# A change to a kernel

A Trainium2 kernel in raw Bass. Each change is traced through the code before it is run; then its result is given, and at the end why.

## The inputs

The reference program's inputs, by name, type and shape:

~~~text
L0_attn_x: float32 [1, 2048, 128]
L0_attn_Wq: float32 [16, 128, 64]
L0_attn_Wk: float32 [16, 128, 64]
L0_attn_Wv: float32 [16, 128, 64]
L0_attn_Wp: float32 [1024, 128]
L0_attn_bp: float32 [128]
L0_attn_rel_table: float32 [33, 16]
L0_ffn_w_gate: float32 [352, 128]
L0_ffn_w_up: float32 [352, 128]
L0_ffn_w_down: float32 [128, 352]
~~~

## The kernel

This version passes the check below. Parts that the changes do not touch are left out, as marked.

~~~python
from contextlib import ExitStack
import concourse.bass as bass
from concourse import mybir
F32 = mybir.dt.float32
F16 = mybir.dt.float16
BF16 = mybir.dt.bfloat16
I32 = mybir.dt.int32
ALU = mybir.AluOpType
ACT = mybir.ActivationFunctionType
AX = mybir.AxisListType
RMAX = bass.bass_isa.ReduceOp.max
P = 128
T = 2048
C = 128
H = 16
D = 64
I = 352
BLOCK = 16
MAX_REL = 16
NT = T // P
NC4 = T // 512
NCH = T // 256
BAND = P + MAX_REL
VW = 2 * D + 2
BIG = 2.0 ** 100
EPS = 1e-5
GROUPS = []
# ... lines 28 to 31 left out
NG = len(GROUPS)
LAST_GROUP = [max(g for g in range(NG) if GROUPS[g][0] == c) for c in range(NCH)]
def group_columns(g):
    _, tiles = GROUPS[g]
    return tiles[-1][1] + tiles[-1][2]
def band_regions(g):
    c, tiles = GROUPS[g]
    out = []
    for j, col, _ in tiles:
        if j == 2 * c:
            out.append((col, BAND, 0))
        if j == 2 * c + 1:
            out.append((col, P, 0))
        if j == 2 * c - 1:
            out.append((col, MAX_REL, P))
    return out
BANDED = [g for g in range(NG) if band_regions(g)]
N_BAND = sum(len(band_regions(g)) for g in range(NG))
def bands_through(g):
    return sum(len(band_regions(x)) for x in range(g + 1))
def max_items():
    pieces = [(i, n) for i in range(NT) for n in range((i + 1) // 4)]
    items = []
    for a, b in zip(pieces[::2], pieces[1::2]):
        items.append(([(a[0], 512 * a[1], 512, 0), (b[0], 512 * b[1], 512, 512)], [4 * a[0] + a[1], 4 * b[0] + b[1]]))
    for tiles, keys, pitch in (((2, 6), 384, 512), ((10, 14), 384, 512), ((1, 5, 9, 13), 256, 256), ((0, 4, 8, 12), 128, 128)):
        items.append(([(i, 512 * ((i + 1) // 4), keys, pitch * n) for n, i in enumerate(tiles)],
                      [4 * i + (i + 1) // 4 for i in tiles]))
    return items
MAX_ITEMS = max_items()
NM = len(MAX_ITEMS)
MAX_SLOT = {}
_n = 0
for _s in range(3, 17):
    for _k in range(2 if _s >= 13 else 1):
        MAX_SLOT.setdefault(_s, []).append(_n)
        _n += 1
assert _n == NM
PROJ_SLOT = {0: [0], 1: [1], 2: [2], 3: [3]}
MB_SLOT = {17: [0], 18: [1], 19: [2, 3]}
M16_SLOT = 16
LAG = 3
POOL_LO = {g for g in range(NG) if g in (2, 4, 6, 9, 12, 14, 17)}
def lows_through(g, pool):
    return sum(1 for x in range(g + 1) if (x in POOL_LO) == pool)
def misc_events(u, heads=10 ** 9):
    h, s = divmod(u, NG)
    prep = h + 1 < heads
    hh, g = divmod(u - LAG - 1, NG)
    tr = [("tr", hh, LAST_GROUP.index(g))] if g in LAST_GROUP and hh % 2 == 1 and hh > 0 else []
    mbs = [("mb", h + 1, c) for c in MB_SLOT.get(s, []) if prep]
    proj = [("proj", h + 1, c) for c in PROJ_SLOT.get(s, []) if prep]
    return (tr + proj) if proj else mbs[:1] + tr + mbs[1:]
def event_before(u, n, heads):
    if n:
        return misc_events(u, heads)[n - 1]
    u -= 1
    while not misc_events(u, heads):
        u -= 1
    return misc_events(u, heads)[-1]
def layer_kernel(nc, x, wq, wk, wv, wp, bp, rel_table, w_gate, w_up, w_down, out):
    band_dram = nc.dram_tensor("band_scratch", (2, H, P * (BAND + 1)), F32, kind="Internal").ap()
    with ExitStack() as ctx:
        def sb(name, shape, dt=F32):
            return ctx.enter_context(nc.sbuf_tensor(name, shape, dt))
        def pb(name, cols):
            return ctx.enter_context(nc.psum_tensor(name, [P, cols], F32))
        def sem(name):
            return ctx.enter_context(nc.semaphore(name))
        st = [pb("scoresT0", 1024), pb("scoresT1", 1024)]
        mx = pb("max_scores", 1024)
        ov = pb("out_acc", 512)
        misc = pb("misc", 512)
# ... lines 105 to 112 left out
        t_hi = sb("qk_hi", [P, T], F16)
        t_lo = sb("qk_lo", [P, T], F16)
        ops = sb("score_operands", [P, 8, T], F16)
        ma = [ops[:, p, :] for p in (0, 1)]
        sa = [ops[:, 2 + p, :] for p in (0, 1)]
        mb = [ops[:, 4 + p, :] for p in (0, 1)]
        sc = [ops[:, 6 + p, :] for p in (0, 1)]
        pr = sb("probs", [P, 4, 1024])
        pp = sb("probs_parts", [P, 8, 1024], F16)
        ph = [pp[:, b, :] for b in range(4)]
        pl = [pp[:, 4 + b, :] for b in range(4)]
        on = sb("out_pair", [P, NT, P])
        mxp = sb("max_parts", [P, NT, 4])
        mxt = sb("max_tiles", [P, NT])
        m16 = sb("max16", [P, NT], F16)
        rden = sb("rden", [P, 2])
        id32 = sb("id32", [P, P])
# ... lines 130 to 152 left out
        e_scale = k8[:, 1:2]
# ... lines 154 to 163 left out
        def ot(pair):
            v = vo[:].rearrange("p (q two) n -> p q (two n)", two=2)
            return v[:, bass.ds(pair, 1), 0:T].rearrange("p q n -> p (q n)")
        x_in, w_in, wv_in, t_in, small_in = sem("x_in"), sem("w_in"), sem("wv_in"), sem("t_in"), sem("small_in")
        consts = sem("consts")
# ... lines 169 to 171 left out
        bmax_ready, bfac_ready = sem("bmax_ready"), sem("bfac_ready")
        v_ready, v_hi, v_lo = sem("v_ready"), sem("v_hi"), sem("v_lo")
        wquant, wt_ready, wt_done = sem("wquant"), sem("wt_ready"), sem("wt_done")
# ... lines 175 to 177 left out
        proj_ready, qk_hi, qk_lo = sem("proj_ready"), sem("qk_hi_done"), sem("qk_lo_done")
        shuf = [sem(f"shuffled{c}") for c in range(NC4)]
        mx_filled, mx_reduced, m16_ready = sem("mx_filled"), sem("mx_reduced"), sem("m16_ready")
        mxt_ready = sem("mxt_ready")
        mb_ready, mb_done = sem("mb_ready"), sem("mb_done")
        st_ready, exp_done, hi_done = sem("st_ready"), sem("exp_done"), sem("hi_done")
        band_done, lo_dve, lo_pool = sem("band_done"), sem("lo_dve"), sem("lo_pool")
        pv_done, rden_ready, norm_done = sem("pv_done"), sem("rden_ready"), sem("norm_done")
        tr_ready, tr_done = sem("tr_ready"), sem("tr_done")
# ... lines 187 to 193 left out
        def at(i, h, per, k):
            return i * (2 * per) + (h * per + k)
        def held(eng, value):
            if not isinstance(value, int):
                eng.compute_val(value)
            return value
        def load_w(sp, i, h):
            p = h % 2
            for n, w in enumerate((wq, wk)):
                src = w[bass.ds(i * 2 + h, 1), :, :].rearrange("o c d -> (o c) d")
                sp.dma_start(wqk[p][:, D * n:D * n + D], src).then_inc(w_loaded[p], 16)
        def shuffle(sp, i, h):
            p = h % 2
            parts = [held(sp, at(i, h, NC4, c + 1)) for c in range(NC4)]
            free = held(sp, at(i, h - 1, NG, 1)) if h else 0
            for c in range(NC4):
                cols = slice(512 * c, 512 * c + 512)
                sp.wait_ge(qk_lo, parts[c])
                if h:
                    sp.wait_ge(st_ready, free)
                for dst, src in ((ma[p][0:D], t_hi[0:D]), (ma[p][D:P], t_hi[0:D]), (sa[p][0:D], t_hi[D:P]),
                                 (sa[p][D:P], t_lo[D:P]), (mb[p][0:D], t_lo[0:D]), (sc[p][0:D], t_hi[D:P])):
                    sp.dma_start(dst[:, cols], src[:, cols]).then_inc(shuf[c], 16)
        def load_v(sp, i, h):
            p = h % 2
            if h >= 1:
                sp.wait_ge(pv_done, at(i, h - 1, NG, 1))
            src = v16[:, bass.ds(i * 2 + h, 1), :, :].rearrange("p o t w -> p (o t w)")
            sp.dma_start(vs[p][:, :], src).then_inc(v_loaded[p], 16)
        def misc_free(pe, i, event):
            kind, h, c = event
            if kind == "proj":
                pe.wait_ge(qk_lo, at(i, h, NC4, c + 1))
            elif kind == "mb":
                pe.wait_ge(mb_done, at(i, h, NC4, c + 1))
            else:
                pe.wait_ge(tr_done, i * NCH + ((h - 1) // 2 * NCH + c + 1))
        def project(pe, i, h, c):
            p = h % 2
            pe.wait_ge(w_loaded[p], i * 32 + (h // 2 + 1) * 32)
            pe.matmul(misc[:, 0:512], wqk[p][:], xt[:, 512 * c:512 * c + 512], start=True, stop=True).then_inc(proj_ready, 1)
        def max_fill(pe, i, h, n):
            p = h % 2
            segs, _ = MAX_ITEMS[n]
            for c in range(max(t for t, _, _, _ in segs) // 4 + 1):
                pe.wait_ge(shuf[c], i * 192 + 96 * (h + 1))
            if h or n:
                pe.wait_ge(mx_reduced, at(i, h, NM, n))
            for t, key, keys, col in segs:
                end = (t + 1) * P
                own = key <= t * P < key + keys
                beside = not own and key <= t * P - MAX_REL < key + keys
                last = pe.matmul(mx[:, col:col + keys], ma[p][:, t * P:t * P + P], sa[p][:, key:key + keys],
                                 start=True, stop=not (own or beside))
                if own:
                    a = max(key, t * P - MAX_REL) if t else 0
                    b0 = a - (t * P - MAX_REL)
                    last = pe.matmul(mx[:, col + a - key:col + end - key], idb[:],
                                     bias_max[:, bass.ds(i * 2 + h, 1), b0:BAND].rearrange("p o n -> p (o n)"),
                                     start=False, stop=True)
                if beside:
                    a = t * P - MAX_REL
                    last = pe.matmul(mx[:, col + a - key:col + keys], idb[:],
                                     bias_max[:, bass.ds(i * 2 + h, 1), 0:MAX_REL].rearrange("p o n -> p (o n)"),
                                     start=False, stop=True)
            last.then_inc(mx_filled, 1)
        def spread_max(pe, i, h, c):
            pe.wait_ge(m16_ready, at(i, h, 1, 1))
            for n in range(4):
                t = 4 * c + n
                last = pe.matmul(misc[:, P * n:P * n + P], m16[:, t:t + 1].to_broadcast([P, P]), id16[:],
                                 start=True, stop=True)
            last.then_inc(mb_ready, 1)
        def scores(pe, i, h, g):
            p, b = h % 2, g % 2
            c, tiles = GROUPS[g]
            if h or g >= 2:
                pe.wait_ge(exp_done, at(i, h, NG, g - 1))
            for n in range(c // 2 + 1):
                pe.wait_ge(shuf[n], i * 192 + 96 * (h + 1))
            pe.wait_ge(mb_done, at(i, h, NC4, c // 2 + 1))
            for j, col, w in tiles:
                q0 = 256 * c + 256 - w
                diagonal = j >= 2 * c
                o = st[b][:, col:col + w]
                keys = slice(j * P, j * P + P)
                pe.matmul(o, sa[p][:, keys], ma[p][:, q0:q0 + w], start=True, stop=False)
                last = pe.matmul(o, sc[p][:, keys], mb[p][:, q0:q0 + w], start=False, stop=not diagonal)
                if diagonal:
                    last = pe.matmul(st[b][:, col:col + P], idb[:], mask_t[:], start=False, stop=True)
            last.then_inc(st_ready, 1)
        def weigh(pe, i, h, g):
            p, b = h % 2, g % 4
            c, tiles = GROUPS[g]
            first = g == 0 or GROUPS[g - 1][0] != c
            if first:
                pe.wait_ge(v_loaded[p], i * 16 + (h // 2 + 1) * 16)
                if h or c:
                    pe.wait_ge(norm_done, at(i, h, NCH, c))
            pe.wait_ge(hi_done, at(i, h, NG, g + 1))
            if g in POOL_LO:
                pe.wait_ge(lo_pool, at(i, h, lows_through(NG - 1, True), lows_through(g, True)))
            else:
                pe.wait_ge(lo_dve, at(i, h, lows_through(NG - 1, False), lows_through(g, False)))
            start = first
            for j, col, w in tiles:
                v_hi1 = vs[p][:, j * VW:j * VW + D + 1]
                v_low = vs[p][:, j * VW + D + 1:j * VW + 2 * D + 1]
                for n in range(w // P):
                    a = n + 2 - w // P
                    o = ov[:, a * (D + 1):a * (D + 1) + D + 1]
                    end = j == 2 * c + a
                    pe.matmul(o, ph[b][:, col + P * n:col + P * n + P], v_hi1, start=start, stop=False,
                              skip_group_check=True)
                    start = False
                    pe.matmul(o, pl[b][:, col + P * n:col + P * n + P], v_hi1, start=False, stop=end,
                              skip_group_check=True)
                    last = pe.matmul(o[:, 0:D], ph[b][:, col + P * n:col + P * n + P], v_low, start=False, stop=end,
                                     skip_group_check=True)
            last.then_inc(pv_done, 1)
        def turn_out(pe, i, h, c):
            pe.wait_ge(norm_done, at(i, h, NCH, c + 1))
            for n in range(2):
                last = pe.transpose(misc[:, P * n:P * n + P], on[:, 2 * c + n, :], id32[:])
            last.then_inc(tr_ready, 1)
        def qk_high(act, i, h, c):
            act.wait_ge(proj_ready, at(i, h, NC4, c + 1))
            if h:
                act.wait_ge(shuf[c], i * 192 + 96 * h)
            act.activation(t_hi[:, 512 * c:512 * c + 512], misc[:, 0:512], ACT.Copy, scale=s_q).then_inc(qk_hi, 1)
        def keep_max(act, i, h, c):
            act.wait_ge(mb_ready, at(i, h, NC4, c + 1))
            if h:
                act.wait_ge(st_ready, at(i, h - 1, NG, 1))
            act.activation(mb[h % 2][D:P, 512 * c:512 * c + 512], misc[D:P, 0:512], ACT.Copy).then_inc(mb_done, 1)
        def keep_out(act, i, h, c):
            act.wait_ge(tr_ready, i * NCH + ((h - 1) // 2 * NCH + c + 1))
            act.activation(ot(i + (h - 1) // 2)[:, 256 * c:256 * c + 256], misc[:, 0:256], ACT.Copy).then_inc(tr_done, 1)
        def exps(act, i, h, g):
            act.wait_ge(st_ready, at(i, h, NG, g + 1))
            if h or g >= 4:
                act.wait_ge(pv_done, at(i, h, NG, g - 3))
            n = group_columns(g)
            act.activation(pr[:, g % 4, 0:n], st[g % 2][:, 0:n], ACT.Exp, scale=e_scale).then_inc(exp_done, 1)
        def prob_high(act, i, h, g):
            act.wait_ge(exp_done, at(i, h, NG, g + 1))
            if g in BANDED:
                act.wait_ge(band_done, at(i, h, N_BAND, bands_through(g)))
            n = group_columns(g)
            act.activation(ph[g % 4][:, 0:n], pr[:, g % 4, 0:n], ACT.Copy).then_inc(hi_done, 1)
        def band(pool, i, h, g):
            if g not in BANDED:
                return
            probs = held(pool, at(i, h, NG, g + 1))
            for col, w, b0 in band_regions(g):
                o = pr[:, g % 4, col:col + w]
                f = bias_factor[:, bass.ds(i * 2 + h, 1), b0:b0 + w].rearrange("p o n -> p (o n)")
                pool.wait_ge(bfac_ready, 1)
                pool.wait_ge(exp_done, probs)
                pool.tensor_tensor(o, o, f, ALU.mult).then_inc(band_done, 1)
        def prob_low(eng, i, h, g, done):
            eng.wait_ge(hi_done, at(i, h, NG, g + 1))
            n = group_columns(g)
            eng.tensor_tensor(pl[g % 4][:, 0:n], pr[:, g % 4, 0:n], ph[g % 4][:, 0:n], ALU.subtract).then_inc(done, 1)
        def qk_low(v, i, h, c):
            v.wait_ge(qk_hi, at(i, h, NC4, c + 1))
            cols = slice(512 * c, 512 * c + 512)
            v.scalar_tensor_tensor(t_lo[:, cols], misc[:, 0:512], s_q, t_hi[:, cols], ALU.mult, ALU.subtract)\
                .then_inc(qk_lo, 1)
        def max_reduce(v, i, h, n):
            segs, outs = MAX_ITEMS[n]
            v.wait_ge(mx_filled, at(i, h, NM, n + 1))
            keys, pitch = segs[0][2], segs[1][3]
            src = mx[:, 0:pitch * len(segs)].rearrange("p (s k) -> p s k", k=pitch)[:, :, 0:keys]
            flat = mxp[:].rearrange("p t n -> p (t n)")
            v.tensor_reduce(flat[:, outs[0]:outs[-1] + 1:outs[1] - outs[0]], src, AX.X, ALU.max).then_inc(mx_reduced, 1)
        def max_combine(v, i, h):
            v.wait_ge(mx_reduced, at(i, h, NM, NM))
            v.tensor_reduce(mxt[:], mxp[:], AX.X, ALU.max).then_inc(mxt_ready, 1)
            v.wait_ge(mxt_ready, at(i, h, 1, 1))
            if h:
                v.wait_ge(mb_ready, at(i, h, NC4, 0))
            v.tensor_scalar(m16[:], mxt[:], 2.0 ** -21, None, ALU.mult).then_inc(m16_ready, 1)
        def normalise(v, i, h, c):
            v.wait_ge(pv_done, at(i, h, NG, LAST_GROUP[c] + 1))
            o = ov[:, 0:2 * (D + 1)].rearrange("p (a d) -> p a d", a=2)
            if h or c:
                v.wait_ge(norm_done, at(i, h, NCH, c))
            v.reciprocal(rden[:].rearrange("p (a o) -> p a o", o=1), o[:, :, D:D + 1]).then_inc(rden_ready, 1)
            v.wait_ge(rden_ready, at(i, h, NCH, c + 1))
            if h >= 2:
                v.wait_ge(tr_ready, i * NCH + ((h - 2) // 2 * NCH + c + 1))
            v.scalar_tensor_tensor(on[:, 2 * c:2 * c + 2, D * (h % 2):D * (h % 2) + D], o[:, :, 0:D], un_v,
                                   rden[:].rearrange("p (a o) -> p a o", o=1).to_broadcast([P, 2, D]),
                                   ALU.mult, ALU.mult).then_inc(norm_done, 1)
        def lagged(u, lag):
            return divmod(u - lag, NG)
        def slot(engine, eng, i, u, begin=0, end=10 ** 9):
            h, s = divmod(u, NG)
            heads = -(-end // NG)
            here = u < end
            prep = here and h + 1 < heads
            old = lambda lag: begin <= u - lag < end
            events = [(n, e) for n, e in enumerate(misc_events(u, heads)) if e[0] != "tr" or old(LAG + 1)]
            items = MAX_SLOT.get(s, []) if prep else []
            if engine == "pe":
                def use_misc(n, e):
                    misc_free(eng, i, event_before(u, n, heads))
                    {"proj": project, "mb": spread_max, "tr": turn_out}[e[0]](eng, i, e[1], e[2])
                if here:
                    scores(eng, i, h, s)
                early = [(n, e) for n, e in events if (e[0], e[2]) != ("mb", 3)]
                for n, e in early:
                    use_misc(n, e)
                for n in items[:1]:
                    max_fill(eng, i, h + 1, n)
                if old(LAG):
                    weigh(eng, i, *lagged(u, LAG))
                for n in items[1:]:
                    max_fill(eng, i, h + 1, n)
                for n, e in events[len(early):]:
                    use_misc(n, e)
            elif engine == "act":
                if here:
                    exps(eng, i, h, s)
                projected = [e for _, e in events if e[0] == "proj"]
                if projected:
                    for _, e in events:
                        if e[0] == "tr":
                            keep_out(eng, i, e[1], e[2])
                for e in projected:
                    qk_high(eng, i, e[1], e[2])
                if old(1):
                    prob_high(eng, i, *lagged(u, 1))
                for _, e in events:
                    if e[0] == "mb":
                        keep_max(eng, i, e[1], e[2])
                    if e[0] == "tr" and not projected:
                        keep_out(eng, i, e[1], e[2])
            elif engine == "pool":
                if here:
                    band(eng, i, h, s)
                if old(1) and (u - 1) % NG in POOL_LO:
                    prob_low(eng, i, *lagged(u, 1), lo_pool)
            elif engine == "dve":
                if prep:
                    for c in PROJ_SLOT.get(s, []):
                        qk_low(eng, i, h + 1, c)
                for n in items[:1]:
                    max_reduce(eng, i, h + 1, n)
                if old(2) and (u - 2) % NG not in POOL_LO:
                    prob_low(eng, i, *lagged(u, 2), lo_dve)
# ... lines 446 to 449 left out
                for n in items[1:]:
                    max_reduce(eng, i, h + 1, n)
                if prep and s == M16_SLOT:
                    max_combine(eng, i, h + 1)
        def steps(engine, eng):
            for u in range(LAG + 1):
                slot(engine, eng, 0, u)
            with eng.Fori(0, H // 2 - 1) as i:
                for u in range(LAG + 1, LAG + 1 + 2 * NG):
                    slot(engine, eng, i, u)
            for u in range(LAG + 1, 2 * NG + LAG + 1):
                slot(engine, eng, H // 2 - 1, u, begin=0, end=2 * NG)
        def fp4(v, src, dst, a, b, n, link):
            nb = n // BLOCK
            blocks = lambda t: t[:, 0:n].rearrange("p (b e) -> p b e", e=BLOCK)
            wide = lambda t: t[:, 0:nb].rearrange("p (b o) -> p b o", o=1).to_broadcast([P, nb, BLOCK])
            link(v.tensor_reduce(amax[:, 0:nb], blocks(src), AX.X, ALU.max, apply_absolute_value=True))
            link(v.tensor_scalar(qscale[:, 0:nb], amax[:, 0:nb], 1.0 / 6.0, 1e-12, ALU.mult, ALU.max))
            link(v.reciprocal(amax[:, 0:nb], qscale[:, 0:nb]))
            link(v.tensor_scalar(qinv[:, 0:nb], amax[:, 0:nb], 1.0 - 2.0 ** -22, None, ALU.mult))
            link(v.tensor_tensor(blocks(a), blocks(src), wide(qinv), ALU.mult))
            link(v.tensor_scalar(b[:, 0:n].bitcast(I32), a[:, 0:n].bitcast(I32), 0x7F800000, None, ALU.bitwise_and))
            link(v.tensor_scalar(b[:, 0:n], b[:, 0:n], 1.0, 1.5 * 2.0 ** 22, ALU.max, ALU.mult))
            link(v.tensor_tensor(a[:, 0:n], a[:, 0:n], b[:, 0:n], ALU.add))
            link(v.tensor_tensor(a[:, 0:n], a[:, 0:n], b[:, 0:n], ALU.subtract))
            return lambda: v.tensor_tensor(blocks(dst), blocks(a), wide(qscale), ALU.mult)
# ... lines 476 to 478 left out
        def _(sp):
# ... lines 480 to 497 left out
            sp.dma_start(pf[:, 0:H * BAND].rearrange("p (h c) -> p h c", h=H),
                         tiles[1].rearrange("h p c -> p h c")).then_inc(band_in, 16)
            shuffle(sp, 0, 0)
            sp.wait_ge(v_lo, 2 * NT)
            load_v(sp, 0, 0)
            with sp.Fori(0, H // 2 - 1) as i:
                for h in (1, 2):
                    shuffle(sp, i, h)
                    load_v(sp, i, h)
                    sp.wait_ge(proj_ready, at(i, h, NC4, 0))
                    load_w(sp, i, h + 1)
            shuffle(sp, H // 2 - 1, 1)
            load_v(sp, H // 2 - 1, 1)
# ... lines 511 to 556 left out
        CONSTS_1 = 18
        @block.scalar
        def _(act):
# ... lines 560 to 582 left out
            for n in range(4):
                act.wait_ge(wt_ready, min(n, 2) + 1)
                src, dst = ((st[0][:, 0:I], wgu[:, 0:I]), (st[1][:, 0:I], wgu[:, I:2 * I]),
                            (mx[:, 0:2 * C], wd[:, 0:2, :].rearrange("p k c -> p (k c)")),
                            (mx[0:rest, 2 * C:3 * C], wd[0:rest, 2, :]))[n]
                act.activation(dst, src, ACT.Copy).then_inc(wt_done, 1)
            for c in range(NC4):
                qk_high(act, 0, 0, c)
            for c in range(NC4):
                if c == 0:
                    act.wait_ge(v_ready, 2 * NT)
                keep_max(act, 0, 0, c)
# ... lines 595 to 614 left out
        def _(pe):
# ... lines 616 to 647 left out
            for c in range(NC4):
                if c:
                    misc_free(pe, 0, ("proj", 0, c - 1))
                project(pe, 0, 0, c)
            pe.wait_ge(wt_done, 4)
            pe.wait_ge(bmax_ready, 1)
            pe.wait_ge(consts, CONSTS_1 + 2)
            for n in range(NM):
                max_fill(pe, 0, 0, n)
            for c in range(NC4):
                misc_free(pe, 0, ("mb", 0, c - 1) if c else ("proj", 0, NC4 - 1))
                spread_max(pe, 0, 0, c)
            steps("pe", pe)
            pe.wait_ge(exp_done, H * NG)
            pe.wait_ge(tr_done, H // 2 * NCH)
            pe.wait_ge(norm_done, H * NCH)
            with pe.Fori(0, NC4) as q:
                for k in range(H // 2):
# ... lines 666 to 700 left out
        def _(v):
            n_links = [0]
            def link(ins):
                n_links[0] += 1
                ins.then_inc(dve, 1)
                v.wait_ge(dve, n_links[0])
# ... lines 707 to 761 left out
            for n in range(NM):
                max_reduce(v, 0, 0, n)
            max_combine(v, 0, 0)
            steps("dve", v)
            v.wait_ge(tr_done, H // 2 * NCH)
            v.wait_ge(pv_done, H * NG)
            base = n_links[0]
            def ln_stats(q, k, tlink):
                for t in range(4):
                    tlink(v.bn_stats(bn[:, t, :], res[:, C * t:C * t + C]))
                v.memset(rstd[:], 0.0).then_inc(rstd_free, 1)
                for t in range(4):
                    v.bn_aggr(mv[:, t, :], bn[:, t, :]).then_inc(mv_rd, 1)
                v.wait_ge(mv_rd, q * 8 + 4 * k)
                v.wait_ge(rstd_free, q * 2 + k)
                tlink(v.tensor_copy(rstd[:], mv[:, :, 0]))
                tlink(v.tensor_scalar(mv[:, :, 1], mv[:, :, 1], EPS, None, ALU.add))
                tlink(v.reciprocal(mv[:, :, 0], mv[:, :, 1]))
                tlink(v.tensor_copy(mv[:, :, 1], rstd[:]))
                v.sem_inc(var_rd, 1)
                v.wait_ge(std_rd, q * 2 + k)
            def ln_apply(dst, tlink):
                for t in range(4):
                    tlink(v.tensor_scalar(dst[:, C * t:C * t + C], res[:, C * t:C * t + C], mv[:, t, 1:2],
                                          rstd[:, t:t + 1], ALU.subtract, ALU.mult))
            TAIL_LINKS = 2 * (8 + 4) + 2 + 2 * FP4_LINKS
            with v.Fori(0, NC4) as q:
                count = [0]
                def tlink(ins):
                    count[0] += 1
                    ins.then_inc(dve, 1)
                    v.wait_ge(dve, q * TAIL_LINKS + (base + count[0]))
# ... lines 794 to 816 left out
_INS = ['L0_attn_x', 'L0_attn_Wq', 'L0_attn_Wk', 'L0_attn_Wv', 'L0_attn_Wp', 'L0_attn_bp', 'L0_attn_rel_table',
        'L0_ffn_w_gate', 'L0_ffn_w_up', 'L0_ffn_w_down']
_OUTS = [((1, T, C), 'float32')]
def kernel(**inputs):
# ... lines 821 to 826 left out
    for name in _INS:
        a = _np.ascontiguousarray(inputs[name])
        arrays[f"in_{name}_dram"] = a
        args.append(nc.dram_tensor(f"in_{name}_dram", a.shape, _mybir.dt.from_np(a.dtype), kind="ExternalInput").ap())
    for i, (shape, dtype) in enumerate(_OUTS):
        dt = _mybir.dt.from_np(_np.dtype(dtype))
        args.append(nc.dram_tensor(f"out_{i}_dram", shape, dt, kind="ExternalOutput").ap())
# ... lines 834 to 838 left out
~~~

## The check

Each version is built for the chip and then run in the instruction-level simulator with its race detector on. The run must end, and the outputs must be finite and agree with the reference within bounds. A version can fail by a data race, a semaphore race, a deadlock, NaN or inf, wrong values, a read of memory that it has not written, or a refusal by the build. The simulator fills memory that was never written with NaN and refuses most reads of bytes that still belong to an earlier tile.

## Change 1, to the kernel above

~~~diff
--- before.py
+++ after.py
@@ -49,46 +49,48 @@
 N_BAND = sum(len(band_regions(g)) for g in range(NG))
 def bands_through(g):
     return sum(len(band_regions(x)) for x in range(g + 1))
-def max_items():
-    pieces = [(i, n) for i in range(NT) for n in range((i + 1) // 4)]
+def max_items(tiles):
+    pieces = [(i, n) for i in tiles for n in range((i + 1) // 4)]
     items = []
     for a, b in zip(pieces[::2], pieces[1::2]):
         items.append(([(a[0], 512 * a[1], 512, 0), (b[0], 512 * b[1], 512, 512)], [4 * a[0] + a[1], 4 * b[0] + b[1]]))
-    for tiles, keys, pitch in (((2, 6), 384, 512), ((10, 14), 384, 512), ((1, 5, 9, 13), 256, 256), ((0, 4, 8, 12), 128, 128)):
-        items.append(([(i, 512 * ((i + 1) // 4), keys, pitch * n) for n, i in enumerate(tiles)],
-                      [4 * i + (i + 1) // 4 for i in tiles]))
+    for keys, pitch in ((384, 512), (256, 256), (128, 128)):
+        pair = [i for i in tiles if (i + 1) % 4 == keys // P]
+        items.append(([(i, 512 * ((i + 1) // 4), keys, pitch * n) for n, i in enumerate(pair)],
+                      [4 * i + (i + 1) // 4 for i in pair]))
     return items
-MAX_ITEMS = max_items()
+NM0 = len(max_items(range(NT // 2)))
+MAX_ITEMS = max_items(range(NT // 2)) + max_items(range(NT // 2, NT))
 NM = len(MAX_ITEMS)
-MAX_SLOT = {}
-_n = 0
-for _s in range(3, 17):
-    for _k in range(2 if _s >= 13 else 1):
-        MAX_SLOT.setdefault(_s, []).append(_n)
-        _n += 1
-assert _n == NM
-PROJ_SLOT = {0: [0], 1: [1], 2: [2], 3: [3]}
-MB_SLOT = {17: [0], 18: [1], 19: [2, 3]}
-M16_SLOT = 16
-LAG = 3
-POOL_LO = {g for g in range(NG) if g in (2, 4, 6, 9, 12, 14, 17)}
-def lows_through(g, pool):
-    return sum(1 for x in range(g + 1) if (x in POOL_LO) == pool)
-def misc_events(u, heads=10 ** 9):
+assert NM == NG
+HI_LAG, LO_LAG, LAG = 2, 3, 4
+NR = 5
+MAX_AT = 2
+PEEL = 6
+PRE_ITEMS = NM - MAX_AT
+POOL_LO = {g for g in range(NG) if g in (1, 3, 5, 7, 9, 11, 13, 15, 16, 17, 19)}
+DVE_HI = {g for g in range(NG) if g in (2, 4, 8, 12, 14, 16, 18)}
+def through(g, kind):
+    return sum(1 for x in range(g + 1) if x in kind)
+ACT_HI = {g for g in range(NG) if g not in DVE_HI}
+DVE_LO = {g for g in range(NG) if g not in POOL_LO}
+BANK_USES = {1: ("proj", 1, 3), 3: ("mb", 0, 2), 5: ("mb", 0, 3), 9: ("mb", 1, 0), 11: ("mb", 1, 1),
+             14: ("proj", 2, 0), 17: ("proj", 2, 1), 19: ("proj", 2, 2)}
+ODD_USES = {7: ("tr", 0, 0), 12: ("tr", 0, 1), 16: ("tr", 0, 2)}
+EVEN_USES = {4: ("tr", -1, 3)}
+FIRST_USES = [("proj", 0, c) for c in range(NC4)] + [("mb", 0, 0), ("mb", 0, 1)] + [("proj", 1, c) for c in range(3)]
+def bank_use(u, heads=10 ** 9):
     h, s = divmod(u, NG)
-    prep = h + 1 < heads
-    hh, g = divmod(u - LAG - 1, NG)
-    tr = [("tr", hh, LAST_GROUP.index(g))] if g in LAST_GROUP and hh % 2 == 1 and hh > 0 else []
-    mbs = [("mb", h + 1, c) for c in MB_SLOT.get(s, []) if prep]
-    proj = [("proj", h + 1, c) for c in PROJ_SLOT.get(s, []) if prep]
-    return (tr + proj) if proj else mbs[:1] + tr + mbs[1:]
-def event_before(u, n, heads):
-    if n:
-        return misc_events(u, heads)[n - 1]
+    kind, dh, c = {**BANK_USES, **(ODD_USES if h % 2 else EVEN_USES)}.get(s, (None, 0, 0))
+    hh = h + dh
+    if kind is None or hh < 0 or hh >= heads:
+        return None
+    return kind, hh, c
+def use_before(u, heads):
     u -= 1
-    while not misc_events(u, heads):
+    while u >= 0 and not bank_use(u, heads):
         u -= 1
-    return misc_events(u, heads)[-1]
+    return bank_use(u, heads) if u >= 0 else FIRST_USES[-1]
 def layer_kernel(nc, x, wq, wk, wv, wp, bp, rel_table, w_gate, w_up, w_down, out):
     band_dram = nc.dram_tensor("band_scratch", (2, H, P * (BAND + 1)), F32, kind="Internal").ap()
     with ExitStack() as ctx:
@@ -117,7 +119,7 @@
         sa = [ops[:, 2 + p, :] for p in (0, 1)]
         mb = [ops[:, 4 + p, :] for p in (0, 1)]
         sc = [ops[:, 6 + p, :] for p in (0, 1)]
-        pr = sb("probs", [P, 4, 1024])
+        pr = sb("probs", [P, NR, 1024])
         pp = sb("probs_parts", [P, 8, 1024], F16)
         ph = [pp[:, b, :] for b in range(4)]
         pl = [pp[:, 4 + b, :] for b in range(4)]
@@ -176,11 +178,11 @@
         w_loaded = [sem("w_loaded0"), sem("w_loaded1")]
         v_loaded = [sem("v_loaded0"), sem("v_loaded1")]
         proj_ready, qk_hi, qk_lo = sem("proj_ready"), sem("qk_hi_done"), sem("qk_lo_done")
-        shuf = [sem(f"shuffled{c}") for c in range(NC4)]
+        shuf = [sem(f"shuffled{c}") for c in range(2)]
         mx_filled, mx_reduced, m16_ready = sem("mx_filled"), sem("mx_reduced"), sem("m16_ready")
         mxt_ready = sem("mxt_ready")
         mb_ready, mb_done = sem("mb_ready"), sem("mb_done")
-        st_ready, exp_done, hi_done = sem("st_ready"), sem("exp_done"), sem("hi_done")
+        st_ready, exp_done, hi_act, hi_dve = sem("st_ready"), sem("exp_done"), sem("hi_act"), sem("hi_dve")
         band_done, lo_dve, lo_pool = sem("band_done"), sem("lo_dve"), sem("lo_pool")
         pv_done, rden_ready, norm_done = sem("pv_done"), sem("rden_ready"), sem("norm_done")
         tr_ready, tr_done = sem("tr_ready"), sem("tr_done")
@@ -202,24 +204,33 @@
             for n, w in enumerate((wq, wk)):
                 src = w[bass.ds(i * 2 + h, 1), :, :].rearrange("o c d -> (o c) d")
                 sp.dma_start(wqk[p][:, D * n:D * n + D], src).then_inc(w_loaded[p], 16)
-        def shuffle(sp, i, h):
+        def shuffle(sp, i, h, half):
             p = h % 2
-            parts = [held(sp, at(i, h, NC4, c + 1)) for c in range(NC4)]
-            free = held(sp, at(i, h - 1, NG, 1)) if h else 0
-            for c in range(NC4):
-                cols = slice(512 * c, 512 * c + 512)
-                sp.wait_ge(qk_lo, parts[c])
-                if h:
-                    sp.wait_ge(st_ready, free)
-                for dst, src in ((ma[p][0:D], t_hi[0:D]), (ma[p][D:P], t_hi[0:D]), (sa[p][0:D], t_hi[D:P]),
-                                 (sa[p][D:P], t_lo[D:P]), (mb[p][0:D], t_lo[0:D]), (sc[p][0:D], t_hi[D:P])):
-                    sp.dma_start(dst[:, cols], src[:, cols]).then_inc(shuf[c], 16)
+            parts = held(sp, at(i, h, NC4, 2 * half + 2))
+            free = held(sp, at(i, h - 1, NG, 0)) if h >= 2 else 0
+            cols = slice(1024 * half, 1024 * half + 1024)
+            sp.wait_ge(qk_lo, parts)
+            if h >= 2:
+                sp.wait_ge(st_ready, free)
+            both = ops[0:D, 2 + p:8:4, cols]
+            sp.dma_start(both, t_hi[D:P, cols].rearrange("p (o n) -> p o n", o=1).to_broadcast([D, 2, 1024]))\
+                .then_inc(shuf[half], 16)
+            for dst, src in ((ma[p][0:D], t_hi[0:D]), (ma[p][D:P], t_hi[0:D]), (sa[p][D:P], t_lo[D:P]),
+                             (mb[p][0:D], t_lo[0:D])):
+                sp.dma_start(dst[:, cols], src[:, cols]).then_inc(shuf[half], 16)
         def load_v(sp, i, h):
             p = h % 2
-            if h >= 1:
-                sp.wait_ge(pv_done, at(i, h - 1, NG, 1))
+            if h >= 2:
+                sp.wait_ge(pv_done, at(i, h - 1, NG, 0))
             src = v16[:, bass.ds(i * 2 + h, 1), :, :].rearrange("p o t w -> p (o t w)")
             sp.dma_start(vs[p][:, :], src).then_inc(v_loaded[p], 16)
+        def fetch(sp, i, h, more=True):
+            shuffle(sp, i, h, 0)
+            if more:
+                sp.wait_ge(proj_ready, at(i, h - 1, NC4, NC4))
+                load_w(sp, i, h + 1)
+            shuffle(sp, i, h, 1)
+            load_v(sp, i, h)
         def misc_free(pe, i, event):
             kind, h, c = event
             if kind == "proj":
@@ -227,7 +238,7 @@
             elif kind == "mb":
                 pe.wait_ge(mb_done, at(i, h, NC4, c + 1))
             else:
-                pe.wait_ge(tr_done, i * NCH + ((h - 1) // 2 * NCH + c + 1))
+                pe.wait_ge(tr_done, i * NC4 + ((h - 1) // 2 * NC4 + c + 1))
         def project(pe, i, h, c):
             p = h % 2
             pe.wait_ge(w_loaded[p], i * 32 + (h // 2 + 1) * 32)
@@ -235,8 +246,7 @@
         def max_fill(pe, i, h, n):
             p = h % 2
             segs, _ = MAX_ITEMS[n]
-            for c in range(max(t for t, _, _, _ in segs) // 4 + 1):
-                pe.wait_ge(shuf[c], i * 192 + 96 * (h + 1))
+            pe.wait_ge(shuf[0 if n < NM0 else 1], i * 160 + 80 * (h + 1))
             if h or n:
                 pe.wait_ge(mx_reduced, at(i, h, NM, n))
             for t, key, keys, col in segs:
@@ -258,7 +268,7 @@
                                      start=False, stop=True)
             last.then_inc(mx_filled, 1)
         def spread_max(pe, i, h, c):
-            pe.wait_ge(m16_ready, at(i, h, 1, 1))
+            pe.wait_ge(m16_ready, at(i, h, 2, c // 2 + 1))
             for n in range(4):
                 t = 4 * c + n
                 last = pe.matmul(misc[:, P * n:P * n + P], m16[:, t:t + 1].to_broadcast([P, P]), id16[:],
@@ -269,8 +279,6 @@
             c, tiles = GROUPS[g]
             if h or g >= 2:
                 pe.wait_ge(exp_done, at(i, h, NG, g - 1))
-            for n in range(c // 2 + 1):
-                pe.wait_ge(shuf[n], i * 192 + 96 * (h + 1))
             pe.wait_ge(mb_done, at(i, h, NC4, c // 2 + 1))
             for j, col, w in tiles:
                 q0 = 256 * c + 256 - w
@@ -290,11 +298,8 @@
                 pe.wait_ge(v_loaded[p], i * 16 + (h // 2 + 1) * 16)
                 if h or c:
                     pe.wait_ge(norm_done, at(i, h, NCH, c))
-            pe.wait_ge(hi_done, at(i, h, NG, g + 1))
-            if g in POOL_LO:
-                pe.wait_ge(lo_pool, at(i, h, lows_through(NG - 1, True), lows_through(g, True)))
-            else:
-                pe.wait_ge(lo_dve, at(i, h, lows_through(NG - 1, False), lows_through(g, False)))
+            kind, done = (POOL_LO, lo_pool) if g in POOL_LO else (DVE_LO, lo_dve)
+            pe.wait_ge(done, at(i, h, len(kind), through(g, kind)))
             start = first
             for j, col, w in tiles:
                 v_hi1 = vs[p][:, j * VW:j * VW + D + 1]
@@ -312,14 +317,14 @@
                                      skip_group_check=True)
             last.then_inc(pv_done, 1)
         def turn_out(pe, i, h, c):
-            pe.wait_ge(norm_done, at(i, h, NCH, c + 1))
-            for n in range(2):
-                last = pe.transpose(misc[:, P * n:P * n + P], on[:, 2 * c + n, :], id32[:])
+            pe.wait_ge(norm_done, at(i, h, NCH, 2 * c + 2))
+            for n in range(4):
+                last = pe.transpose(misc[:, P * n:P * n + P], on[:, 4 * c + n, :], id32[:])
             last.then_inc(tr_ready, 1)
         def qk_high(act, i, h, c):
             act.wait_ge(proj_ready, at(i, h, NC4, c + 1))
             if h:
-                act.wait_ge(shuf[c], i * 192 + 96 * h)
+                act.wait_ge(shuf[c // 2], i * 160 + 80 * h)
             act.activation(t_hi[:, 512 * c:512 * c + 512], misc[:, 0:512], ACT.Copy, scale=s_q).then_inc(qk_hi, 1)
         def keep_max(act, i, h, c):
             act.wait_ge(mb_ready, at(i, h, NC4, c + 1))
@@ -327,34 +332,38 @@
                 act.wait_ge(st_ready, at(i, h - 1, NG, 1))
             act.activation(mb[h % 2][D:P, 512 * c:512 * c + 512], misc[D:P, 0:512], ACT.Copy).then_inc(mb_done, 1)
         def keep_out(act, i, h, c):
-            act.wait_ge(tr_ready, i * NCH + ((h - 1) // 2 * NCH + c + 1))
-            act.activation(ot(i + (h - 1) // 2)[:, 256 * c:256 * c + 256], misc[:, 0:256], ACT.Copy).then_inc(tr_done, 1)
+            act.wait_ge(tr_ready, i * NC4 + ((h - 1) // 2 * NC4 + c + 1))
+            act.activation(ot(i + (h - 1) // 2)[:, 512 * c:512 * c + 512], misc[:, 0:512], ACT.Copy).then_inc(tr_done, 1)
         def exps(act, i, h, g):
             act.wait_ge(st_ready, at(i, h, NG, g + 1))
-            if h or g >= 4:
-                act.wait_ge(pv_done, at(i, h, NG, g - 3))
+            if h or g >= NR:
+                act.wait_ge(pv_done, at(i, h, NG, g - NR + 1))
             n = group_columns(g)
-            act.activation(pr[:, g % 4, 0:n], st[g % 2][:, 0:n], ACT.Exp, scale=e_scale).then_inc(exp_done, 1)
-        def prob_high(act, i, h, g):
-            act.wait_ge(exp_done, at(i, h, NG, g + 1))
+            act.activation(pr[:, g % NR, 0:n], st[g % 2][:, 0:n], ACT.Exp, scale=e_scale).then_inc(exp_done, 1)
+        def prob_high(eng, i, h, g):
+            eng.wait_ge(exp_done, at(i, h, NG, g + 1))
             if g in BANDED:
-                act.wait_ge(band_done, at(i, h, N_BAND, bands_through(g)))
+                eng.wait_ge(band_done, at(i, h, N_BAND, bands_through(g)))
             n = group_columns(g)
-            act.activation(ph[g % 4][:, 0:n], pr[:, g % 4, 0:n], ACT.Copy).then_inc(hi_done, 1)
+            if g in DVE_HI:
+                eng.tensor_copy(ph[g % 4][:, 0:n], pr[:, g % NR, 0:n]).then_inc(hi_dve, 1)
+            else:
+                eng.activation(ph[g % 4][:, 0:n], pr[:, g % NR, 0:n], ACT.Copy).then_inc(hi_act, 1)
         def band(pool, i, h, g):
             if g not in BANDED:
                 return
             probs = held(pool, at(i, h, NG, g + 1))
             for col, w, b0 in band_regions(g):
-                o = pr[:, g % 4, col:col + w]
+                o = pr[:, g % NR, col:col + w]
                 f = bias_factor[:, bass.ds(i * 2 + h, 1), b0:b0 + w].rearrange("p o n -> p (o n)")
                 pool.wait_ge(bfac_ready, 1)
                 pool.wait_ge(exp_done, probs)
                 pool.tensor_tensor(o, o, f, ALU.mult).then_inc(band_done, 1)
         def prob_low(eng, i, h, g, done):
-            eng.wait_ge(hi_done, at(i, h, NG, g + 1))
+            kind, hi = (DVE_HI, hi_dve) if g in DVE_HI else (ACT_HI, hi_act)
+            eng.wait_ge(hi, at(i, h, len(kind), through(g, kind)))
             n = group_columns(g)
-            eng.tensor_tensor(pl[g % 4][:, 0:n], pr[:, g % 4, 0:n], ph[g % 4][:, 0:n], ALU.subtract).then_inc(done, 1)
+            eng.tensor_tensor(pl[g % 4][:, 0:n], pr[:, g % NR, 0:n], ph[g % 4][:, 0:n], ALU.subtract).then_inc(done, 1)
         def qk_low(v, i, h, c):
             v.wait_ge(qk_hi, at(i, h, NC4, c + 1))
             cols = slice(512 * c, 512 * c + 512)
@@ -367,13 +376,14 @@
             src = mx[:, 0:pitch * len(segs)].rearrange("p (s k) -> p s k", k=pitch)[:, :, 0:keys]
             flat = mxp[:].rearrange("p t n -> p (t n)")
             v.tensor_reduce(flat[:, outs[0]:outs[-1] + 1:outs[1] - outs[0]], src, AX.X, ALU.max).then_inc(mx_reduced, 1)
-        def max_combine(v, i, h):
-            v.wait_ge(mx_reduced, at(i, h, NM, NM))
-            v.tensor_reduce(mxt[:], mxp[:], AX.X, ALU.max).then_inc(mxt_ready, 1)
-            v.wait_ge(mxt_ready, at(i, h, 1, 1))
+        def max_combine(v, i, h, half):
+            rows = slice(NT // 2 * half, NT // 2 * half + NT // 2)
+            v.wait_ge(mx_reduced, at(i, h, NM, NM if half else NM0))
+            v.tensor_reduce(mxt[:, rows], mxp[:, rows, :], AX.X, ALU.max).then_inc(mxt_ready, 1)
+            v.wait_ge(mxt_ready, at(i, h, 2, half + 1))
             if h:
-                v.wait_ge(mb_ready, at(i, h, NC4, 0))
-            v.tensor_scalar(m16[:], mxt[:], 2.0 ** -21, None, ALU.mult).then_inc(m16_ready, 1)
+                v.wait_ge(mb_ready, at(i, h - 1, NC4, 2 * half + 2))
+            v.tensor_scalar(m16[:, rows], mxt[:, rows], 2.0 ** -21, None, ALU.mult).then_inc(m16_ready, 1)
         def normalise(v, i, h, c):
             v.wait_ge(pv_done, at(i, h, NG, LAST_GROUP[c] + 1))
             o = ov[:, 0:2 * (D + 1)].rearrange("p (a d) -> p a d", a=2)
@@ -382,7 +392,7 @@
             v.reciprocal(rden[:].rearrange("p (a o) -> p a o", o=1), o[:, :, D:D + 1]).then_inc(rden_ready, 1)
             v.wait_ge(rden_ready, at(i, h, NCH, c + 1))
             if h >= 2:
-                v.wait_ge(tr_ready, i * NCH + ((h - 2) // 2 * NCH + c + 1))
+                v.wait_ge(tr_ready, i * NC4 + ((h - 2) // 2 * NC4 + c // 2 + 1))
             v.scalar_tensor_tensor(on[:, 2 * c:2 * c + 2, D * (h % 2):D * (h % 2) + D], o[:, :, 0:D], un_v,
                                    rden[:].rearrange("p (a o) -> p a o", o=1).to_broadcast([P, 2, D]),
                                    ALU.mult, ALU.mult).then_inc(norm_done, 1)
@@ -390,74 +400,57 @@
             return divmod(u - lag, NG)
         def slot(engine, eng, i, u, begin=0, end=10 ** 9):
             h, s = divmod(u, NG)
-            heads = -(-end // NG)
+            heads = end // NG
             here = u < end
-            prep = here and h + 1 < heads
             old = lambda lag: begin <= u - lag < end
-            events = [(n, e) for n, e in enumerate(misc_events(u, heads)) if e[0] != "tr" or old(LAG + 1)]
-            items = MAX_SLOT.get(s, []) if prep else []
+            use = bank_use(u, heads)
+            item = (s - MAX_AT) % NM
+            hm = h if s < MAX_AT else h + 1
+            has_item = hm < heads
             if engine == "pe":
-                def use_misc(n, e):
-                    misc_free(eng, i, event_before(u, n, heads))
-                    {"proj": project, "mb": spread_max, "tr": turn_out}[e[0]](eng, i, e[1], e[2])
                 if here:
                     scores(eng, i, h, s)
-                early = [(n, e) for n, e in events if (e[0], e[2]) != ("mb", 3)]
-                for n, e in early:
-                    use_misc(n, e)
-                for n in items[:1]:
-                    max_fill(eng, i, h + 1, n)
+                if use:
+                    misc_free(eng, i, use_before(u, heads))
+                    {"proj": project, "mb": spread_max, "tr": turn_out}[use[0]](eng, i, use[1], use[2])
+                if has_item:
+                    max_fill(eng, i, hm, item)
                 if old(LAG):
                     weigh(eng, i, *lagged(u, LAG))
-                for n in items[1:]:
-                    max_fill(eng, i, h + 1, n)
-                for n, e in events[len(early):]:
-                    use_misc(n, e)
             elif engine == "act":
                 if here:
                     exps(eng, i, h, s)
-                projected = [e for _, e in events if e[0] == "proj"]
-                if projected:
-                    for _, e in events:
-                        if e[0] == "tr":
-                            keep_out(eng, i, e[1], e[2])
-                for e in projected:
-                    qk_high(eng, i, e[1], e[2])
-                if old(1):
-                    prob_high(eng, i, *lagged(u, 1))
-                for _, e in events:
-                    if e[0] == "mb":
-                        keep_max(eng, i, e[1], e[2])
-                    if e[0] == "tr" and not projected:
-                        keep_out(eng, i, e[1], e[2])
+                if use:
+                    {"proj": qk_high, "mb": keep_max, "tr": keep_out}[use[0]](eng, i, use[1], use[2])
+                if old(HI_LAG) and (u - HI_LAG) % NG in ACT_HI:
+                    prob_high(eng, i, *lagged(u, HI_LAG))
             elif engine == "pool":
                 if here:
                     band(eng, i, h, s)
-                if old(1) and (u - 1) % NG in POOL_LO:
-                    prob_low(eng, i, *lagged(u, 1), lo_pool)
+                if old(LO_LAG) and (u - LO_LAG) % NG in POOL_LO:
+                    prob_low(eng, i, *lagged(u, LO_LAG), lo_pool)
             elif engine == "dve":
-                if prep:
-                    for c in PROJ_SLOT.get(s, []):
-                        qk_low(eng, i, h + 1, c)
-                for n in items[:1]:
-                    max_reduce(eng, i, h + 1, n)
-                if old(2) and (u - 2) % NG not in POOL_LO:
-                    prob_low(eng, i, *lagged(u, 2), lo_dve)
+                if use and use[0] == "proj":
+                    qk_low(eng, i, use[1], use[2])
+                if has_item:
+                    max_reduce(eng, i, hm, item)
+                if old(HI_LAG) and (u - HI_LAG) % NG in DVE_HI:
+                    prob_high(eng, i, *lagged(u, HI_LAG))
+                if old(LO_LAG) and (u - LO_LAG) % NG in DVE_LO:
+                    prob_low(eng, i, *lagged(u, LO_LAG), lo_dve)
                 if old(LAG):
                     hh, g = lagged(u, LAG)
                     if g in LAST_GROUP:
                         normalise(eng, i, hh, LAST_GROUP.index(g))
-                for n in items[1:]:
-                    max_reduce(eng, i, h + 1, n)
-                if prep and s == M16_SLOT:
-                    max_combine(eng, i, h + 1)
+                if has_item and item in (NM0 - 1, NM - 1):
+                    max_combine(eng, i, hm, item // (NM - 1))
         def steps(engine, eng):
-            for u in range(LAG + 1):
+            for u in range(PEEL):
                 slot(engine, eng, 0, u)
             with eng.Fori(0, H // 2 - 1) as i:
-                for u in range(LAG + 1, LAG + 1 + 2 * NG):
+                for u in range(PEEL, PEEL + 2 * NG):
                     slot(engine, eng, i, u)
-            for u in range(LAG + 1, 2 * NG + LAG + 1):
+            for u in range(PEEL, 2 * NG + LAG + 1):
                 slot(engine, eng, H // 2 - 1, u, begin=0, end=2 * NG)
         def fp4(v, src, dst, a, b, n, link):
             nb = n // BLOCK
@@ -497,17 +490,16 @@
             sp.dma_start(bias_factor[:], tiles[0].rearrange("h p c -> p h c")).then_inc(band_in, 16)
             sp.dma_start(pf[:, 0:H * BAND].rearrange("p (h c) -> p h c", h=H),
                          tiles[1].rearrange("h p c -> p h c")).then_inc(band_in, 16)
-            shuffle(sp, 0, 0)
+            shuffle(sp, 0, 0, 0)
+            shuffle(sp, 0, 0, 1)
             sp.wait_ge(v_lo, 2 * NT)
             load_v(sp, 0, 0)
-            with sp.Fori(0, H // 2 - 1) as i:
-                for h in (1, 2):
-                    shuffle(sp, i, h)
-                    load_v(sp, i, h)
-                    sp.wait_ge(proj_ready, at(i, h, NC4, 0))
-                    load_w(sp, i, h + 1)
-            shuffle(sp, H // 2 - 1, 1)
-            load_v(sp, H // 2 - 1, 1)
+            fetch(sp, 0, 1)
+            with sp.Fori(0, H // 2 - 2) as i:
+                fetch(sp, i, 2)
+                fetch(sp, i, 3)
+            fetch(sp, H // 2 - 2, 2)
+            fetch(sp, H // 2 - 2, 3, more=False)
             o = out[0].rearrange("(q t p) c -> q p t c", p=P, t=4)
             sp.sem_inc(out_sem, 16)
             with sp.Fori(0, NC4) as q:
@@ -586,12 +578,9 @@
                             (mx[:, 0:2 * C], wd[:, 0:2, :].rearrange("p k c -> p (k c)")),
                             (mx[0:rest, 2 * C:3 * C], wd[0:rest, 2, :]))[n]
                 act.activation(dst, src, ACT.Copy).then_inc(wt_done, 1)
-            for c in range(NC4):
-                qk_high(act, 0, 0, c)
-            for c in range(NC4):
-                if c == 0:
-                    act.wait_ge(v_ready, 2 * NT)
-                keep_max(act, 0, 0, c)
+            act.wait_ge(v_ready, 2 * NT)
+            for kind, h, c in FIRST_USES:
+                {"proj": qk_high, "mb": keep_max}[kind](act, 0, h, c)
             steps("act", act)
             with act.Fori(0, NC4) as q:
                 act.wait_ge(y_ps, q + 1)
@@ -645,21 +634,21 @@
                         last = pe.transpose(mx[0:w, P * t:P * t + P], hq[:, 6 * C + P * t:6 * C + P * t + w], id32[:])
                 last.then_inc(wt_ready, 1)
             pe.wait_ge(band_row, 1)
-            for c in range(NC4):
-                if c:
-                    misc_free(pe, 0, ("proj", 0, c - 1))
-                project(pe, 0, 0, c)
-            pe.wait_ge(wt_done, 4)
-            pe.wait_ge(bmax_ready, 1)
-            pe.wait_ge(consts, CONSTS_1 + 2)
-            for n in range(NM):
-                max_fill(pe, 0, 0, n)
-            for c in range(NC4):
-                misc_free(pe, 0, ("mb", 0, c - 1) if c else ("proj", 0, NC4 - 1))
-                spread_max(pe, 0, 0, c)
+            for n, (kind, h, c) in enumerate(FIRST_USES):
+                if n == NC4:
+                    pe.wait_ge(wt_done, 4)
+                    pe.wait_ge(bmax_ready, 1)
+                    pe.wait_ge(consts, CONSTS_1 + 2)
+                    for item in range(NM0):
+                        max_fill(pe, 0, 0, item)
+                if n:
+                    misc_free(pe, 0, FIRST_USES[n - 1])
+                {"proj": project, "mb": spread_max}[kind](pe, 0, h, c)
+            for item in range(NM0, PRE_ITEMS):
+                max_fill(pe, 0, 0, item)
             steps("pe", pe)
             pe.wait_ge(exp_done, H * NG)
-            pe.wait_ge(tr_done, H // 2 * NCH)
+            pe.wait_ge(tr_done, H // 2 * NC4)
             pe.wait_ge(norm_done, H * NCH)
             with pe.Fori(0, NC4) as q:
                 for k in range(H // 2):
@@ -759,11 +748,15 @@
             v.wait_ge(wquant, 1)
             for c in range(NC4):
                 qk_low(v, 0, 0, c)
-            for n in range(NM):
-                max_reduce(v, 0, 0, n)
-            max_combine(v, 0, 0)
+            for item in range(NM0):
+                max_reduce(v, 0, 0, item)
+            max_combine(v, 0, 0, 0)
+            for c in range(3):
+                qk_low(v, 0, 1, c)
+            for item in range(NM0, PRE_ITEMS):
+                max_reduce(v, 0, 0, item)
             steps("dve", v)
-            v.wait_ge(tr_done, H // 2 * NCH)
+            v.wait_ge(tr_done, H // 2 * NC4)
             v.wait_ge(pv_done, H * NG)
             base = n_links[0]
             def ln_stats(q, k, tlink):
~~~

### Trace

1. Hunks in diff order.
 - `max_items(tiles)`: two halves, `NM0`, `NM`. New constants `HI_LAG, LO_LAG = 2, 3`, `NR = 5`, `PEEL = 6`; `LAG` goes from 3 to 4. `DVE_HI` and `POOL_LO` sets, misc bank schedule.
 - `pr` grows from 4 to 5 buffers; `ph` and `pl` stay at 4.
 - `shuf` goes from 4 to 2 semaphores; `hi_done` splits into `hi_act` and `hi_dve`.
 - `shuffle`, `load_v`, `fetch`: five DMAs per half, one a broadcast into `sa` and `sc`.
 - `max_fill`, `spread_max`, `scores`, `weigh`, `turn_out`: new wait values; `scores` loses its `shuf` waits.
 - `exps`, `prob_high`, `band`, `prob_low`: `g % NR`, with `prob_high` on ACT or DVE.
 - `max_combine` by halves; `normalise` waits on the coarser `tr_ready`.
 - `slot`, `steps`, SP loop, and the ACT, PE and DVE preambles.

2. Counts. Tiles 0..7 give 6 full pieces, so 3 items, plus 3 partial items: `NM0` = 6. Tiles 8..15 give 22 pieces, so 11, plus 3: 14. `NM` = 20. The `GROUPS` build is left out, but c has 256(2c+1)+128 columns; at most 1024 per group gives 1,1,2,2,3,3,4,4 = 20, and the former slots ran to 19. `LAST_GROUP` is then 0,1,3,5,8,11,15,19. Output strides such as (2,6): 8 and 25, step 17, are regular. The assertion holds.

3. Shuffle. Does `ops[0:D, 2 + p:8:4, cols]` name `sa` and `sc`? Indices 2+p and 6+p: yes. Five DMAs times 16 = 80, matching `i * 160 + 80 * (h + 1)`. Only the source repeats, which the Trainium skill's DMA page permits. Reuse of parity p waits for `st_ready` at (h-1)*20, so every score of head h-2 is done. The next batch on one `shuf` follows `qk_lo`, which follows `qk_high`'s full wait. Closed.

4. SP loop. `fetch(sp, 0, 1)` handles head 1, the loop heads 2..13, the two trailing calls heads 14 and 15. `load_w` for head h+1 waits until head h-1 is projected. Head h+1's first projection is at slot 14 of head h-1, after that fetch's load; head h's last chunk is at slot 1. No cycle appears. `load_v` waits for all weighing through head h-2, matching its parity.

5. Scores without `shuf` waits: the PE queue has already waited `shuf[0]` at item 0 and `shuf[1]` at item 6 of the same head. Closed by `pe.wait_ge(shuf[0 if n < NM0 else 1], ...)`.

6. Maxima. Items 18 and 19 of head h run in slots 0 and 1; `mb` 2 and 3 in slots 3 and 5, before groups 6 and 12 need them. The first half combines in slot 7, with `mb` 0 and 1 in slots 9 and 11. `m16` halves are rewritten after `mb_ready` reaches 2 or 4 for the previous head. Preamble: items 0..5, combine, `mb` 0 and 1, three head-1 projections, items 6..17, in the same order on PE and DVE.

7. Misc bank. Order: `FIRST_USES` ends at proj(1,2), slot 1 is proj(1,3), then `mb` in 3 and 5. Transpose 3 of a pair lies at u = 44, inside the loop's 6..45. Each use waits for its predecessor's reader. `turn_out` 2 at slot 16 needs normalise of c=5, whose group 11 is weighed at slot 15. Closed.

8. `pr` reuse. `exps(g)` waits `pv_done` = g-4, so group g-5 has been weighed, and 20 is divisible by 5. The first loop trip has g=6, at least `NR`. Closed for `pr`.

9. `ph` reuse is different: `ph[g % 4]` was last read by `weigh(g-4)`, while `exps(g)` only proves groups through g-5. What proves g-4?
 - ACT in steady state: slot g+2 runs `exps(g+2)` before `prob_high(g)`; it waits `pv_done` = g-2. Covered.
 - DVE in steady state: slot g+2 first runs `max_reduce`, whose `mx_filled` comes from a PE `max_fill` after slot g+1's `weigh(g-3)`. The Trainium skill's TensorE page says matmuls complete in program order. Covered.

10. Does that cover survive the tail? There `heads` = 2, and for h=1 (head 15) with s at least 2, `hm = h + 1` = 2, so `has_item` is false and DVE has no `max_reduce`. Remaining DVE evidence is `normalise`, which waits `pv_done`. For `DVE_HI` groups: 2 is covered by the previous head's 19; 4 by 0 and 1; 8 by 5; 12 by 8; 14 by 11; 18 by 15. For 16, groups 12 and 13 are not in `LAST_GROUP`.

11. Follow g=16 of head 15. DVE at slot 18 executes `eng.tensor_copy(ph[g % 4]...)` on `ph[0]` after `exp_done` for group 16. That exp waited for `pv_done` of group 11 and for `scores(16)`, which precedes `weigh(12)` in PE slot 16. `prob_low(14)`, in DVE slot 17, waits only `hi_dve`. A `band_done` wait, if any, comes from Pool, which saw only `exp_done`. PE's `weigh(12)` reads `ph[0]` as weights. No wait links its completion to the DVE write.

12. The ACT side at the very end: `prob_high(19)` runs at u = 41, where `here` is false, so no `exps` precedes it beyond `exps(19)`, which waited `pv_done` = 15, groups through 14. `ph[3]` belongs to group 15, weighed in PE slot 39 after `scores(19)`. `band_done` for 19 again proves only `exp_done`. Last `keep_out` on ACT before it is transpose 2 at slot 36, too early. A second unordered pair.

13. `pl` in the tail: `prob_low(16)` on Pool follows `band(19)` in its slot, if 19 is banded, as the diagonal group should be; that waits `exp_done` of 19, proving groups through 14. The others inherit from step 10. No separate finding is needed.

14. Space and left-out lines. `pr` adds 4 KiB per partition; the total cannot be formed from the printed lines. The moved `v_ready` wait on ACT sits before the projections; its producer is left out, and no fault is asserted there.

15. Weighing. Semaphore counts, bank order and SP order agree, and no deadlock was found. The faults are in head 15: `ph[0]` written by DVE for group 16 while `weigh(12)` may still read it, then `ph[3]` for group 19 against `weigh(15)`. Timing may often separate them, but no semaphore chain does. Forecast: a data race on `probs_parts`, met first at group 16 of the last head.

Verdict before the run: it fails with a data race (chance of passing: 17 in 100).

### Result

The version failed with a data race.

~~~text
RaceCondition: Single-core race (core 0)
WRITE(probs_parts) without proper synchronization with prior op READ(probs_parts) which is PE instruction #10337, but this WRITE is only synchronized with PE instructions through #10330.
Prior Instruction I-5007 :  PE Matmult out=[dt.float32@out_acc_set:[[512, 128], [1, 64]]] in=[dt.float16@v_head1_set+65:[[2080, 128], [1, 64]], dt.float16@probs_parts_set:[[8192, 128], [1, 128]]] start_tensor_calc=False stop_tensor_calc=False tile_size=(128, 128) tile_position=(0, 0) 
Current Instruction I-6249 : DVE TensorCopy wait:S[exp_done]>=317 out=[dt.float16@probs_parts_set:[[8192, 128], [1, 1024]]] in=[dt.float32@probs_set+1024:[[5120, 128], [1, 1024]]]  update:S[hi_dve]++1
~~~

## Trying a fix

Step 11 found this fault: `exp_done` >= 317 is head 15, group 16; the copy from `probs`+1024 writes `ph[0]`. PE #10337 reads it, beyond the proven #10330. Waiting on `pv_done` inside `prob_high` supplies the order on both engines, mending step 12 too.

~~~diff
--- before.py
+++ after.py
@@ -342,4 +342,6 @@
             act.activation(pr[:, g % NR, 0:n], st[g % 2][:, 0:n], ACT.Exp, scale=e_scale).then_inc(exp_done, 1)
         def prob_high(eng, i, h, g):
+            if h or g >= 4:
+                eng.wait_ge(pv_done, at(i, h, NG, g - 3))
             eng.wait_ge(exp_done, at(i, h, NG, g + 1))
             if g in BANDED:
~~~

The wait counts `weigh(g - 4)`, the last reader of `ph[g % 4]` and `pl[g % 4]`; `prob_low` inherits it through `hi_act` or `hi_dve`. For group 16 of head 15 the count is 313. That weighing stands in PE slot g, while `prob_high(g)` stands in slot g + 2, so no cycle should arise. No buffer or semaphore is added. The remaining risk is a second fault hidden in the tail or in left-out lines. Chance of passing: 85 in 100.

The patched version passed the check.

The run confirms that the added wait orders the reuse, and no second fault appeared in the simulator; the patched version was not run on a chip. This cures the fault. On ACT in steady state the wait is redundant, since `exps(g + 2)` already proves more. The five `pr` buffers stay. Restoring `g - 3` in `exps` would also order it, but would give up the reach that `NR = 5` bought.

## Why change 1 failed

The rule is that a ring's writer must be ordered after the last reader of the same buffer on another engine, by a wait or a chain of waits that reaches that reader. It comes from the code and the message. Before the change, `pv_done, at(i, h, NG, g - 3)` in `exps` served all three four-buffer rings, `pr`, `ph` and `pl`. After it, `g - NR + 1` proves only the group five back, while `ph` and `pl` are still four deep. The Trainium skill's overview says engines run in parallel and synchronise only through semaphores, so a chip may overwrite probabilities still being read.

The trace in hindsight. Steps 9 to 11 decided it, and they hold: the loss of `max_reduce` in the tail left group 16 without a chain.

Step 13 is false where it says "The others inherit from step 10". Step 10 lists only `DVE_HI` groups, without 19. `prob_low(19)` on Pool waits only for `hi_act` of 19, which proved `pv_done` through group 14, yet it overwrites `pl[3]`, last read by `weigh(15)`.

The second fault, in step 12, holds in the code, though no message names it. The patched version has neither gap: `prob_high(19)` waits for group 15, and `prob_low(19)` follows it. Step 2 guessed the left-out `GROUPS`, and step 13 guessed that group 19 is banded. The doubt of step 14 raised no error in the patched version.

To carry over. When one of several rings indexed by the same group gets deeper, check that each ring's writer is still ordered after that ring's own last reader, and recheck in the drained tail any order that came only from neighbouring work.
